# Two-layer graph network on a dense 2048-node adjacency with layer norm

A Trainium2 kernel in raw Bass, and a series of changes to it. Each change is traced through the code, then its result is given.

The sync engine streams `adj` through eight `stage` slots, and the tensor engine transposes the upper bf16 half of every entry into two `tmp` banks, from which the vector engine fills `adjT`. The tensor engine then counts later neighbours by matmul, the scalar engine turns the counts into bf16 weight bit patterns, and weighted sums of `sup` in `acc` give layer 0, followed by a layer norm into `x1`. Layer 1 multiplies `x1` by its weights, averages over neighbours with `adjT`, normalises and stores `outs`. Meanwhile `look` tests each entry for being 0 or 1; if any is not, `weighted` is positive and every engine except GpSimd enters a slower `general` branch that recomputes all 16 row tiles from `adj`. Everything is ordered by hand-written semaphores: `tmp_full` and `tmp_read` pass 39 bank fills, `looked` and `tmp_full` release `stage` slots, and `g_loaded`, `g_done`, `g_chain` and `g_stored` order the general branch.

## The inputs

The reference program's inputs, by name, type and shape:

~~~text
x: float32 [2048, 64]
adj: float32 [2048, 2048]
L0_gnn_weight: float32 [64, 64]
L0_gnn_bias: float32 [64]
L1_gnn_W: float32 [128, 64]
L1_gnn_b: float32 [64]
~~~

## The kernel

This version passes the check below.

~~~python
from contextlib import ExitStack
import concourse.bass as bass
from concourse import mybir
P = 128
N, D = 2048, 64
NB = N // P
PARTS = 3
PD = PARTS * D
CH = 512
RT = CH // P
PAIRS = N // (2 * CH)
QB = 4
UNITS = 2 * NB // QB
RING = 8
WRING = 4
LAG = 3
PT = 2 * RT
SECOND = NB
FINISH = SECOND + LAG + 1
TS = 256
NEIGH = 100
EXP1 = 128
LN_EPS = 1e-5
SS_MIN = 1e-24
GENERAL_STEPS = (12, 20)
SUP_SCALE = 2.0 ** (127 - NEIGH)
LAYER1 = [(0, 0), (0, 1), (1, 0), (0, 2), (0, 3), (1, 1), (0, 4), (1, 2), (0, 5), (1, 3), (1, 4), (1, 5)]
LAST = 1
ALU = mybir.AluOpType
ACT = mybir.ActivationFunctionType
AX_X = mybir.AxisListType.X
F32 = mybir.dt.float32
BF16 = mybir.dt.bfloat16
I16 = mybir.dt.int16
I32 = mybir.dt.int32
def build(nc, x, adj, w0, b0, w1, b1, out):
    with ExitStack() as ctx:
        def sb(name, shape, dt):
            return ctx.enter_context(nc.sbuf_tensor(name, shape, dt))
        def psum(name, shape, dt):
            return ctx.enter_context(nc.psum_tensor(name, shape, dt))
        def sem(name):
            return ctx.enter_context(nc.semaphore(name))
        stage = sb("stage", [P, RING, RT, QB * P], F32)
        adjT = sb("adjT", [P, NB, N], BF16)
        wts = sb("wts", [P, 2, WRING, CH], BF16)
        xs = sb("xs", [P, NB, D], F32)
        xb = sb("xb", [P, NB, D], F32)
        xT = sb("xT", [P, NB // 2, P], F32)
        sup32 = sb("sup32", [P, NB, D], F32)
        left32 = sb("left32", [P, NB, D], F32)
        sup = sb("sup", [P, NB, PD], BF16)
        x1 = sb("x1", [P, NB, D], F32)
        x1T = sb("x1T", [P, PT // 2, P], F32)
        yu = sb("yu", [P, NB, 2, D], F32)
        ysp = sb("ysp", [P, NB, PD + 2], BF16)
        suffix = sb("suffix", [P, P], BF16)
        rest = sb("rest", [P, P], BF16)
        ident16 = sb("ident16", [P, P], BF16)
        ident32 = sb("ident32", [P, P], F32)
        wd0 = sb("wd0", [P, 2, D], F32)
        wd1 = sb("wd1", [P, 2, 2, D], F32)
        b0row = sb("b0row", [P, D], F32)
        b1row = sb("b1row", [P, D], F32)
        t0 = sb("t0", [P, 2 * PT, D], F32)
        t1 = sb("t1", [P, 2 * PT, D], F32)
        t2 = sb("t2", [P, 2 * PT, D], F32)
        var = sb("var", [P, 2, 2 * PT], F32)
        root = sb("root", [P, 2, 2 * PT], F32)
        small = sb("small", [P, 4, 2 * PT], F32)
        outs = sb("outs", [P, NB, D], F32)
        verdict = sb("verdict", [P, CH * 2], BF16)
        odd = sb("odd", [P, SECOND * 2], F32)
        odd_sum = sb("odd_sum", [P, 1], F32)
        ones = sb("ones", [P, 1], F32)
        weighted = sb("weighted", [P, 1], I32)
        def over_stage(k):
            return stage[:, k, :, :].rearrange("p r n -> p (r n)")
        g_adj, g_keep, g_decay, g_wts, g_opT, g_least = (over_stage(k) for k in (0, 1, 2, 4, 5, 6))
        g_ends = stage[:, 3, 0, 0:1]
        g_decay1 = stage[:, 2:4, :, :].rearrange("p k r n -> p (k r n)")[:, 1:N + 1]
        g_y = over_stage(7)[:, 0:NB * (D + 2)].rearrange("p (t n) -> p t n", t=NB)
        g_sup = left32
        acc = psum("acc", [P, PT, TS], F32)
        tmp = psum("tmp", [P, 2, CH], F32)
        cnt = psum("cnt", [P, 2, CH], F32)
        agg = [cnt[:, :, :].rearrange("p b (h n) -> p (b h) n", h=2), acc[:, 0:RT, :], acc[:, RT:PT, :],
               tmp[:, :, :].rearrange("p b (h n) -> p (b h) n", h=2)]
        x_loaded = [sem(f"x_loaded{h}") for h in range(2)]
        w0_loaded = sem("w0_loaded")
        par_loaded = sem("par_loaded")
        adj_loaded = [sem(f"adj_loaded{i}") for i in range(RING)]
        wd_zeroed = sem("wd_zeroed")
        zeroed = sem("zeroed")
        ident32_ready = sem("ident32_ready")
        consts = sem("consts")
        xT_done = sem("xT_done")
        xT_ready = sem("xT_ready")
        sup_done = sem("sup_done")
        sup_steps = sem("sup_steps")
        sup_left = sem("sup_left")
        biased = sem("biased")
        scaled = sem("scaled")
        added = sem("added")
        squared = sem("squared")
        normed = sem("normed")
        summed = sem("summed")
        centred = sem("centred")
        spreads = sem("spreads")
        sup_ready = sem("sup_ready")
        tmp_full = sem("tmp_full")
        tmp_read = sem("tmp_read")
        cnt_done = [sem(f"cnt_done{i}") for i in range(2)]
        w_ready = [sem(f"w_ready{i}") for i in range(2)]
        w_used = [sem(f"w_used{i}") for i in range(2)]
        acc_read = sem("acc_read")
        x1_ready = sem("x1_ready")
        y_ready = sem("y_ready")
        diag_ready = sem("diag_ready")
        agg_done = sem("agg_done")
        chain = sem("chain")
        to_root = sem("to_root")
        rooted = sem("rooted")
        out_ready = sem("out_ready")
        looked = sem("looked")
        odd_ready = sem("odd_ready")
        weighted_ready = sem("weighted_ready")
        g_start = sem("g_start")
        g_loaded = sem("g_loaded")
        g_operand = sem("g_operand")
        g_turned = sem("g_turned")
        g_turned_read = sem("g_turned_read")
        g_product = sem("g_product")
        g_done = sem("g_done")
        g_chain = sem("g_chain")
        g_to_root = sem("g_to_root")
        g_rooted = sem("g_rooted")
        g_x1 = sem("g_x1")
        g_y_done = sem("g_y_done")
        g_stored = sem("g_stored")
        stored = sem("stored")
        groups = [(p, NB // 2 - 1 - k, c) for p in range(PAIRS) for k in range(NB // 2) for c in range(2)]
        fills = []
        for i, g in enumerate(groups):
            if i == FINISH + 5:
                fills += [("x1T", 0)]
            if i == FINISH + 6:
                fills += [("yu", 0, 0), ("yu", 0, 1)]
            fills.append(("adj", g))
        fills += [("x1T", 1), ("yu", 1, 0), ("yu", 1, 1)]
        fills += [("odd",)]
        number = {f: i for i, f in enumerate(fills)}
        def unit(p, bp, c):
            return p * UNITS + (NB // QB - 1 - bp // 2) * 2 + c
        def nth(p, b):
            return p * NB + NB - 1 - b
        x_v = x.rearrange("(t p) d -> p t d", p=P)
        out_v = out.rearrange("(t p) d -> p t d", p=P)
        adj_v = adj.rearrange("(c r p) (q n) -> c q p r n", r=RT, p=P, n=QB * P)
        block = ctx.enter_context(nc.Block())
        @block.sync
        def _(sp):
            for h in (1, 0):
                sp.dma_start(xs[:, h * PT:(h + 1) * PT, :], x_v[:, h * PT:(h + 1) * PT, :]).then_inc(x_loaded[h], 16)
            for p in range(PAIRS):
                for q in range(NB // QB):
                    for c in range(2):
                        u = p * UNITS + 2 * q + c
                        if u >= RING:
                            v = u - RING
                            old = (v // UNITS, 2 * (NB // QB - 1 - v % UNITS // 2), v % 2)
                            sp.wait_ge(tmp_full, number[("adj", old)] + 1)
                            sp.wait_ge(looked, groups.index(old) + 1)
                        sp.dma_start(stage[:, u % RING, :, :],
                                     adj_v[2 * p + c, NB // QB - 1 - q]).then_inc(adj_loaded[u % RING], 16)
            for g in range(2):
                sp.wait_ge(out_ready, g + 1)
                sp.dma_start(out_v[:, g * PT:(g + 1) * PT, :],
                             outs[:, g * PT:(g + 1) * PT, :]).then_inc(stored, 16)
            sp.wait_ge(stored, 32)
            sp.wait_ge(weighted_ready, 1)
            with sp.If(sp.value_load(weighted[0:1, 0:1]) > 0):
                sp.wait_ge(g_start, 1)
                for layer in range(2):
                    with sp.Fori(0, NB) as t:
                        n = t + layer * NB
                        sp.wait_ge(g_done, n + 1)
                        sp.dma_start(g_adj, adj[bass.ds(t * P, P), :]).then_inc(g_loaded, 16)
                        if layer == 1:
                            sp.wait_ge(g_done, n + 2)
                            sp.dma_start(out[bass.ds(t * P, P), :], outs[:, 0, :]).then_inc(g_stored, 16)
                sp.wait_ge(g_stored, 16 * (NB + 1))
        @block.gpsimd
        def _(pool):
            nc.gpsimd.memset(ident32[:], 0.0).then_inc(zeroed, 1)
            nc.gpsimd.memset(ident16[:], 0.0).then_inc(zeroed, 1)
            nc.gpsimd.memset(suffix[:], -float(EXP1)).then_inc(zeroed, 1)
            nc.gpsimd.memset(rest[:], -float(EXP1)).then_inc(zeroed, 1)
            def select(t, op, fill, s=1):
                return nc.gpsimd.affine_select(out=t[:, :], in_=t[:, :], compare_op=op, fill=fill, base=0,
                                               pattern=[[-s, P]], channel_multiplier=s)
            pool.wait_ge(zeroed, 4)
            select(ident32, ALU.not_equal, 1.0).then_inc(ident32_ready, 1)
            select(ident16, ALU.not_equal, 1.0).then_inc(consts, 1)
            pool.wait_ge(consts, 1)
            select(suffix, ALU.is_ge, 0.0).then_inc(consts, 1)
            select(rest, ALU.is_ge, 0.0, -1).then_inc(consts, 1)
            pool.wait_ge(consts, 3)
            select(suffix, ALU.not_equal, float(EXP1 * NEIGH)).then_inc(consts, 1)
            select(rest, ALU.not_equal, -float(EXP1 * (NEIGH + 1))).then_inc(consts, 1)
            nc.gpsimd.memset(ysp[:, :, PD:PD + 2], 1.0).then_inc(consts, 1)
            for p in range(PAIRS):
                for c in range(2):
                    pool.wait_ge(cnt_done[c], (p + 1) * NB)
                for b in range(p * PT, (p + 1) * PT):
                    d = adjT[:, b, b * P:(b + 1) * P]
                    nc.gpsimd.tensor_tensor(d, d, ident16[:, :], ALU.add).then_inc(diag_ready, 1)
                pool.wait_ge(tmp_read, number[("yu", p, 1)] + 1)
                u = yu[:, p * PT:(p + 1) * PT, 1, :]
                nc.gpsimd.tensor_tensor(u, u, b1row[:, :].unsqueeze(1).to_broadcast([P, PT, D]),
                                        ALU.add).then_inc(biased, 1)
            pool.wait_ge(biased, PAIRS)
            for g, step in LAYER1:
                v = slice(PT * g, PT * g + PT)
                if step == 0:
                    pool.wait_ge(scaled, g + 1)
                    nc.gpsimd.tensor_tensor(t0[:, v, :], t0[:, v, :], yu[:, v, 1, :], ALU.add).then_inc(added, 1)
                if step == 2 and g < LAST:
                    pool.wait_ge(normed, g + 1)
                    nc.gpsimd.tensor_tensor(t0[:, v, :], t0[:, v, :], x1[:, v, :], ALU.add).then_inc(summed, 1)
        @block.scalar
        def _(act):
            act.wait_ge(wd_zeroed, 2)
            for h in range(2):
                act.dma_start(wd0[h * D:(h + 1) * D, h, :], w0).then_inc(w0_loaded, 16)
            act.dma_start(b0row[:, :], b0.partition_broadcast(P)).then_inc(par_loaded, 16)
            act.dma_start(b1row[:, :], b1.partition_broadcast(P)).then_inc(par_loaded, 16)
            for h in range(2):
                act.dma_start(wd1[h * D:(h + 1) * D, h, 0, :], w1[D:2 * D, :]).then_inc(par_loaded, 16)
                act.dma_start(wd1[h * D:(h + 1) * D, h, 1, :], w1[0:D, :]).then_inc(par_loaded, 16)
            for k, h in enumerate((1, 0)):
                act.wait_ge(xT_done, k + 1)
                nc.scalar.copy(xT[:, 4 * h:4 * h + 4, :],
                               acc[:, 2 * h:2 * h + 2, :].rearrange("p a (b n) -> p (a b) n", n=P)).then_inc(xT_ready, 1)
            for k, h in enumerate((1, 0)):
                v = slice(h * PT, (h + 1) * PT)
                act.wait_ge(sup_done, k + 1)
                nc.scalar.activation(sup32[:, v, :], acc[:, 4 + 2 * h:6 + 2 * h, :].rearrange("p a (b d) -> p (a b) d", d=D),
                                     ACT.Copy, scale=SUP_SCALE).then_inc(sup_steps, 1)
                act.wait_ge(sup_steps, 3 * k + 1)
                nc.scalar.copy(sup[:, v, 0:D], sup32[:, v, :]).then_inc(sup_steps, 1)
                act.wait_ge(sup_left, k + 1)
                nc.scalar.copy(sup[:, v, D:2 * D], left32[:, v, :]).then_inc(sup_steps, 1)
            def take_root(n, k, v):
                act.wait_ge(to_root, n + 1)
                nc.scalar.activation(root[:, k, v], var[:, k, v], ACT.Sqrt).then_inc(rooted, 1)
            for p in range(PAIRS):
                for b in reversed(range(NB)):
                    for c in range(2):
                        n = nth(p, b)
                        act.wait_ge(cnt_done[c], n + 1)
                        if n >= WRING:
                            act.wait_ge(w_used[c], n - WRING + 1)
                        nc.scalar.activation(wts[:, c, b % WRING, :].bitcast(I16), cnt[:, c, :],
                                             ACT.Relu).then_inc(w_ready[c], 1)
                    if p == 1 and b == NB - 3 - LAG:
                        take_root(0, 0, slice(0, PT))
            take_root(1, 0, slice(0, PT))
            n = 2
            for g, step in LAYER1:
                v = slice(PT * g, PT * g + PT)
                if step == 0:
                    act.wait_ge(added, g + 1)
                    nc.scalar.activation(t1[:, v, :], t0[:, v, :], ACT.Relu).then_inc(squared, 1)
                    act.wait_ge(squared, 2 * g + 1)
                    nc.scalar.activation(t2[:, v, :], t1[:, v, :], ACT.Square).then_inc(squared, 1)
                if step == 1 or step == 4:
                    take_root(n, 1 if step == 1 else 0, v)
                    n += 1
                if step == 3:
                    act.wait_ge(centred, g + 1)
                    nc.scalar.activation(t1[:, v, :], t2[:, v, :], ACT.Square).then_inc(spreads, 1)
            act.wait_ge(weighted_ready, 1)
            with act.If(act.value_load(weighted[0:1, 0:1]) > 0):
                with act.Fori(0, 3 * NB) as n:
                    act.wait_ge(g_to_root, n + 1)
                    nc.scalar.activation(root[:, 0, 0:1], var[:, 0, 0:1], ACT.Sqrt).then_inc(g_rooted, 1)
        @block.vector
        def _(dve):
            steps = [0]
            def link(ins):
                steps[0] += 1
                ins.then_inc(chain, 1)
                dve.wait_ge(chain, steps[0])
            roots = [0]
            def tmp_bank(f):
                n = number[f]
                dve.wait_ge(tmp_full, n + 1)
                return tmp[:, n % 2, :]
            def spread(v):
                return v.unsqueeze(2).to_broadcast([P, v.shape[1], D])
            def inverse_root(k, v):
                roots[0] += 1
                dve.wait_ge(rooted, roots[0])
                y, h = small[:, 2, v], small[:, 3, v]
                link(nc.vector.reciprocal(y, root[:, k, v]))
                link(nc.vector.tensor_tensor(h, y, y, ALU.mult))
                link(nc.vector.scalar_tensor_tensor(out=h, in0=h, scalar=-0.5, in1=var[:, k, v],
                                                    op0=ALU.mult, op1=ALU.mult))
                link(nc.vector.scalar_tensor_tensor(out=h, in0=h, scalar=1.5, in1=y, op0=ALU.add, op1=ALU.mult))
                return spread(h)
            def center(v):
                link(nc.vector.reduce_sum(small[:, 0, v], t0[:, v, :], AX_X))
                link(nc.vector.scalar_tensor_tensor(out=t2[:, v, :], in0=spread(small[:, 0, v]), scalar=-1.0 / D,
                                                    in1=t0[:, v, :], op0=ALU.mult, op1=ALU.add))
            def variance(k, v):
                link(nc.vector.tensor_tensor(t1[:, v, :], t2[:, v, :], t2[:, v, :], ALU.mult))
                link(nc.vector.reduce_sum(small[:, 1, v], t1[:, v, :], AX_X))
                nc.vector.tensor_scalar(var[:, k, v], small[:, 1, v], 1.0 / D, LN_EPS,
                                        ALU.mult, ALU.add).then_inc(to_root, 1)
            def finish_layer0(p, step):
                v, w = slice(0, PT), slice(p * PT, (p + 1) * PT)
                if step == 0:
                    for c in range(2):
                        dve.wait_ge(w_used[c], (p + 1) * NB)
                        sums = acc[:, c * RT:(c + 1) * RT, 0:PD].rearrange("p t (k d) -> p t d k", k=PARTS)
                        nc.vector.reduce_sum(t0[:, c * RT:(c + 1) * RT, :], sums, AX_X).then_inc(acc_read, 1)
                if step == 1:
                    dve.wait_ge(acc_read, 2 * p + 2)
                    link(nc.vector.tensor_tensor(t0[:, v, :], t0[:, v, :], xb[:, w, :], ALU.add))
                    center(v)
                if step == 2:
                    variance(0, v)
                if step == 4:
                    r = inverse_root(0, v)
                    nc.vector.tensor_tensor(x1[:, w, :], t2[:, v, :], r, ALU.mult).then_inc(x1_ready, 1)
                if step == 5:
                    bank = tmp_bank(("x1T", p))
                    nc.vector.tensor_copy(x1T[:, :, :], bank.rearrange("p (k n) -> p k n", k=4)).then_inc(tmp_read, 1)
                if step == 6:
                    for h in range(2):
                        bank = tmp_bank(("yu", p, h))
                        t = p * PT + h * RT
                        nc.vector.tensor_copy(yu[:, t:t + RT, :, :],
                                              bank.rearrange("p (t s d) -> p t s d", t=RT, s=2)).then_inc(tmp_read, 1)
                    dve.wait_ge(tmp_read, number[("yu", p, 1)] + 1)
                if step == 7:
                    link(nc.vector.tensor_copy(ysp[:, w, 0:D], yu[:, w, 0, :]))
                    link(nc.vector.tensor_tensor(t0[:, v, :], yu[:, w, 0, :], ysp[:, w, 0:D], ALU.subtract))
                    link(nc.vector.tensor_copy(ysp[:, w, D:2 * D], t0[:, v, :]))
                    nc.vector.tensor_tensor(ysp[:, w, 2 * D:3 * D], t0[:, v, :], ysp[:, w, D:2 * D],
                                            ALU.subtract).then_inc(y_ready, 1)
            def look(i):
                if i > 0:
                    dve.wait_ge(looked, i)
                p, bp, c = groups[i]
                a = stage[:, unit(p, bp, c) % RING, 2 * (1 - bp % 2):2 * (1 - bp % 2) + 2, :]
                nc.vector.scalar_tensor_tensor(out=verdict[:, :].rearrange("p (r n) -> p r n", r=2), in0=a, scalar=1.0,
                                               in1=a, op0=ALU.is_equal, op1=ALU.not_equal,
                                               accum_out=odd[:, i:i + 1]).then_inc(looked, 1)
            nc.vector.memset(wd0[:], 0.0).then_inc(wd_zeroed, 1)
            nc.vector.memset(wd1[:], 0.0).then_inc(wd_zeroed, 1)
            for i, g in enumerate(groups):
                p, bp, c = g
                if i in (1, 3):
                    k = i // 2
                    v = slice((1 - k) * PT, (2 - k) * PT)
                    dve.wait_ge(sup_steps, 3 * k + 2)
                    nc.vector.tensor_tensor(left32[:, v, :], sup32[:, v, :], sup[:, v, 0:D],
                                            ALU.subtract).then_inc(sup_left, 1)
                    dve.wait_ge(sup_steps, 3 * k + 3)
                    nc.vector.tensor_tensor(sup[:, v, 2 * D:3 * D], left32[:, v, :], sup[:, v, D:2 * D],
                                            ALU.subtract).then_inc(sup_ready, 1)
                if i == 6:
                    dve.wait_ge(par_loaded, 16 * 6)
                    dve.wait_ge(x_loaded[0], 16)
                    dve.wait_ge(x_loaded[1], 16)
                    link(nc.vector.tensor_tensor(xb[:, :, :], xs[:, :, :],
                                                 b0row[:, :].unsqueeze(1).to_broadcast([P, NB, D]), ALU.add))
                if i >= FINISH:
                    finish_layer0(0, i - FINISH)
                bank = tmp_bank(("adj", g))
                i0 = (2 * p + c) * CH
                nc.vector.tensor_scalar(adjT[:, 2 * bp:2 * bp + 2, i0:i0 + CH],
                                        bank.bitcast(BF16).rearrange("p (k n) -> p k n", k=2), 0.0, None,
                                        ALU.not_equal).then_inc(tmp_read, 1)
                look(i)
            nc.vector.memset(ones[:, :], 1.0).then_inc(odd_ready, 1)
            dve.wait_ge(looked, len(groups))
            nc.vector.reduce_sum(odd_sum[:, :], odd[:, :], AX_X).then_inc(odd_ready, 1)
            for step in range(8):
                finish_layer0(1, step)
            bank = tmp_bank(("odd",))
            nc.vector.tensor_copy(weighted[0:1, :], bank[0:1, 0:1]).then_inc(tmp_read, 1)
            dve.wait_ge(tmp_read, len(fills))
            nc.vector.sem_inc(weighted_ready, 1)
            def layer1(g, step):
                v = slice(PT * g, PT * g + PT)
                a, b, c = t0[:, v, :], t1[:, v, :], t2[:, v, :]
                if step == 0:
                    for q in (2 * g, 2 * g + 1):
                        u = slice(RT * q, RT * q + RT)
                        dve.wait_ge(agg_done, q + 1)
                        nc.vector.tensor_scalar(small[:, 2, u], agg[q][:, :, PD], 1.0, None,
                                                ALU.max).then_inc(chain, 1)
                        nc.vector.reduce_sum(t0[:, u, :], agg[q][:, :, 0:PD].rearrange("p t (k d) -> p t d k", k=PARTS),
                                             AX_X).then_inc(chain, 1)
                    steps[0] += 4
                    dve.wait_ge(chain, steps[0])
                    link(nc.vector.reciprocal(small[:, 3, v], small[:, 2, v]))
                    nc.vector.tensor_tensor(a, a, spread(small[:, 3, v]), ALU.mult).then_inc(scaled, 1)
                if step == 1:
                    dve.wait_ge(squared, 2 * g + 2)
                    link(nc.vector.reduce_sum(small[:, 0, v], c, AX_X))
                    nc.vector.tensor_scalar(var[:, 1, v], small[:, 0, v], SS_MIN, None, ALU.max).then_inc(to_root, 1)
                if step == 2:
                    r = inverse_root(1, v)
                    nc.vector.tensor_tensor(a, b, r, ALU.mult).then_inc(normed, 1)
                if step == 3:
                    if g == LAST:
                        dve.wait_ge(normed, g + 1)
                        link(nc.vector.tensor_tensor(a, a, x1[:, v, :], ALU.add))
                    else:
                        dve.wait_ge(summed, g + 1)
                    link(nc.vector.reduce_sum(small[:, 0, v], a, AX_X))
                    nc.vector.scalar_tensor_tensor(out=c, in0=spread(small[:, 0, v]), scalar=-1.0 / D, in1=a,
                                                   op0=ALU.mult, op1=ALU.add).then_inc(centred, 1)
                if step == 4:
                    dve.wait_ge(spreads, g + 1)
                    link(nc.vector.reduce_sum(small[:, 1, v], b, AX_X))
                    nc.vector.tensor_scalar(var[:, 0, v], small[:, 1, v], 1.0 / D, LN_EPS,
                                            ALU.mult, ALU.add).then_inc(to_root, 1)
                if step == 5:
                    dve.wait_ge(centred, g + 1)
                    r = inverse_root(0, v)
                    nc.vector.tensor_tensor(outs[:, v, :], c, r, ALU.mult).then_inc(out_ready, 1)
            for g, step in LAYER1:
                layer1(g, step)
            def general(layer, t):
                n, k = t + layer * NB, [0]
                base = 1 + layer * GENERAL_STEPS[0] * NB
                def glink(ins):
                    k[0] += 1
                    ins.then_inc(g_chain, 1)
                    dve.wait_ge(g_chain, t * GENERAL_STEPS[layer] + (base + k[0]))
                def groot(m):
                    dve.wait_ge(g_rooted, m + 1)
                    y, h = small[:, 2, 0:1], small[:, 3, 0:1]
                    glink(nc.vector.reciprocal(y, root[:, 0, 0:1]))
                    glink(nc.vector.tensor_tensor(h, y, y, ALU.mult))
                    glink(nc.vector.scalar_tensor_tensor(out=h, in0=h, scalar=-0.5, in1=var[:, 0, 0:1],
                                                         op0=ALU.mult, op1=ALU.mult))
                    glink(nc.vector.scalar_tensor_tensor(out=h, in0=h, scalar=1.5, in1=y, op0=ALU.add, op1=ALU.mult))
                    return h
                def gnorm(m, dst, done):
                    glink(nc.vector.reduce_sum(small[:, 0, 0:1], a, AX_X))
                    glink(nc.vector.scalar_tensor_tensor(out=c, in0=small[:, 0, 0:1].to_broadcast([P, D]),
                                                         scalar=-1.0 / D, in1=a, op0=ALU.mult, op1=ALU.add))
                    glink(nc.vector.tensor_tensor(b, c, c, ALU.mult))
                    glink(nc.vector.reduce_sum(small[:, 1, 0:1], b, AX_X))
                    nc.vector.tensor_scalar(var[:, 0, 0:1], small[:, 1, 0:1], 1.0 / D, LN_EPS,
                                            ALU.mult, ALU.add).then_inc(g_to_root, 1)
                    r = groot(m)
                    if layer == 1:
                        dve.wait_ge(g_stored, t * 16 + 16)
                    nc.vector.tensor_scalar(dst, c, r, None, ALU.mult).then_inc(done, 1)
                a, b, c = t0[:, 0, :], t1[:, 0, :], t2[:, 0, :]
                dve.wait_ge(g_loaded, n * 16 + 16)
                if layer == 0:
                    glink(nc.vector.tensor_scalar(g_keep, g_adj, 0.0, 0.5, ALU.is_equal, ALU.max))
                    glink(nc.vector.tensor_tensor_scan(g_decay[:, ::-1], g_keep[:, ::-1], g_least, 1.0,
                                                       ALU.mult, ALU.max))
                    nc.vector.tensor_tensor(g_wts, g_decay1, g_decay, ALU.subtract).then_inc(g_operand, 1)
                else:
                    nc.vector.tensor_copy(g_wts, g_adj).then_inc(g_operand, 1)
                dve.wait_ge(g_turned, n + 1)
                nc.vector.tensor_copy(g_opT, acc[:, :, :].rearrange("p t n -> p (t n)")).then_inc(g_turned_read, 1)
                dve.wait_ge(g_product, n + 1)
                if layer == 0:
                    glink(nc.vector.tensor_tensor(a, tmp[:, 0, 0:D], xb[:, bass.ds(t, 1), :].rearrange("p t d -> p (t d)"),
                                                  ALU.add))
                    glink(nc.vector.tensor_copy(b, a))
                    gnorm(t, x1[:, bass.ds(t, 1), :].rearrange("p t d -> p (t d)"), g_done)
                else:
                    y = g_y[:, bass.ds(t, 1), 0:D].rearrange("p t d -> p (t d)")
                    u = yu[:, bass.ds(t, 1), 1, :].rearrange("p t d -> p (t d)")
                    glink(nc.vector.tensor_scalar(small[:, 2, 0:1], tmp[:, 0, D:D + 1], 1.0, 1.0, ALU.add, ALU.max))
                    glink(nc.vector.reciprocal(small[:, 3, 0:1], small[:, 2, 0:1]))
                    glink(nc.vector.tensor_tensor(a, tmp[:, 0, 0:D], y, ALU.add))
                    glink(nc.vector.scalar_tensor_tensor(out=a, in0=a, scalar=small[:, 3, 0:1], in1=u,
                                                         op0=ALU.mult, op1=ALU.add))
                    glink(nc.vector.tensor_scalar(a, a, 0.0, None, ALU.max))
                    glink(nc.vector.tensor_tensor(b, a, a, ALU.mult))
                    glink(nc.vector.reduce_sum(small[:, 0, 0:1], b, AX_X))
                    nc.vector.tensor_scalar(var[:, 0, 0:1], small[:, 0, 0:1], SS_MIN, None, ALU.max).then_inc(g_to_root, 1)
                    r = groot(t * 2 + NB)
                    glink(nc.vector.scalar_tensor_tensor(out=a, in0=a, scalar=r,
                                                         in1=x1[:, bass.ds(t, 1), :].rearrange("p t d -> p (t d)"),
                                                         op0=ALU.mult, op1=ALU.add))
                    gnorm(t * 2 + NB + 1, outs[:, 0, :], g_done)
                assert k[0] == GENERAL_STEPS[layer], k[0]
            dve.wait_ge(weighted_ready, 1)
            with dve.If(dve.value_load(weighted[0:1, 0:1]) > 0):
                dve.wait_ge(stored, 32)
                nc.vector.sem_inc(g_stored, 16)
                nc.vector.memset(g_least, 2.0 ** -NEIGH).then_inc(g_done, 1)
                nc.vector.tensor_scalar(g_sup[:, :, :], sup32[:, :, :], 2.0 / SUP_SCALE, None, ALU.mult).then_inc(g_chain, 1)
                nc.vector.memset(g_ends, 1.0).then_inc(g_start, 1)
                dve.wait_ge(g_start, 1)
                dve.wait_ge(g_done, 1)
                dve.wait_ge(g_chain, 1)
                with dve.Fori(0, NB) as t:
                    general(0, t)
                dve.wait_ge(g_x1, 1)
                nc.vector.tensor_copy(xT[:, :, :], acc[:, 0:RT, :].rearrange("p a (b n) -> p (a b) n", n=P)).then_inc(g_x1, 1)
                dve.wait_ge(g_x1, 3)
                yv = acc[:, :, :].rearrange("p k (t s d) -> p (k t) s d", t=2, s=2)
                nc.vector.tensor_copy(g_y[:, :, 0:D], yv[:, :, 0, :]).then_inc(g_y_done, 1)
                nc.vector.memset(g_y[:, :, D:D + 2], 1.0).then_inc(g_y_done, 1)
                nc.vector.tensor_tensor(yu[:, :, 1, :], yv[:, :, 1, :],
                                        b1row[:, :].unsqueeze(1).to_broadcast([P, NB, D]), ALU.add).then_inc(g_y_done, 1)
                dve.wait_ge(g_y_done, 3)
                with dve.Fori(0, NB) as t:
                    general(1, t)
        @block.tensor
        def _(pe):
            def tmp_bank(f):
                n = number[f]
                if n >= 2:
                    pe.wait_ge(tmp_read, n - 1)
                return tmp[:, n % 2, :]
            def transpose_adj(i):
                p, bp, c = groups[i]
                u = unit(p, bp, c)
                pe.wait_ge(adj_loaded[u % RING], 16 * (u // RING + 1))
                bank = tmp_bank(("adj", groups[i])).bitcast(BF16)
                halves = stage[:, u % RING, :, :].bitcast(BF16)
                for k in range(2):
                    for r in range(RT):
                        j0 = ((2 * bp + k) % QB) * P
                        last = nc.tensor.transpose(bank[:, k * CH + r * P:k * CH + (r + 1) * P],
                                                   halves[:, r, 2 * j0 + 1:2 * (j0 + P):2], ident16[:, :])
                last.then_inc(tmp_full, 1)
            def count(p, b, c):
                n = nth(p, b)
                i0 = (2 * p + c) * CH
                if n >= 1:
                    pe.wait_ge(w_ready[c], n)
                pe.wait_ge(tmp_read, number[("adj", (p, b // 2, c))] + 1)
                if b < NB - 1:
                    nc.tensor.matmul(cnt[:, c, :], rest[:, :], adjT[:, b + 1, i0:i0 + CH], start=False, stop=False,
                                     skip_group_check=True)
                nc.tensor.matmul(cnt[:, c, :], suffix[:, :], adjT[:, b, i0:i0 + CH], start=(b == NB - 1), stop=True,
                                 skip_group_check=True).then_inc(cnt_done[c], 1)
            def weigh(p, b, c):
                n = nth(p, b)
                pe.wait_ge(w_ready[c], n + 1)
                if p == 0 and b in (NB - 1, PT - 1):
                    pe.wait_ge(sup_ready, 1 if b >= PT else 2)
                if b == NB - 1 and p > 0:
                    pe.wait_ge(acc_read, 2 * (p - 1) + c + 1)
                for r in range(RT):
                    last = nc.tensor.matmul(acc[:, c * RT + r, 0:PD], wts[:, c, b % WRING, r * P:(r + 1) * P],
                                            sup[:, b, :], start=(b == NB - 1 and r % 2 == 0), stop=(b == 0),
                                            skip_group_check=True)
                last.then_inc(w_used[c], 1)
            def transpose_x1(p):
                pe.wait_ge(x1_ready, p + 1)
                bank = tmp_bank(("x1T", p))
                for k in range(4):
                    t = p * PT + 2 * k
                    last = nc.tensor.transpose(bank[:, k * P:(k + 1) * P],
                                               x1[:, t:t + 2, :].rearrange("p t d -> p (t d)"), ident32[:, :])
                last.then_inc(tmp_full, 1)
            def multiply_x1(p):
                pe.wait_ge(par_loaded, 16 * 6)
                pe.wait_ge(tmp_read, number[("x1T", p)] + 1)
                for h in range(2):
                    bank = tmp_bank(("yu", p, h))
                    for k in range(2):
                        last = nc.tensor.matmul(bank[:, k * TS:(k + 1) * TS], x1T[:, 2 * h + k, :],
                                                wd1[:, :, :, :].rearrange("p t s d -> p (t s d)"),
                                                start=True, stop=True)
                    last.then_inc(tmp_full, 1)
            def general(layer, t):
                n = t + layer * NB
                pe.wait_ge(g_operand, n + 1)
                for b in range(NB):
                    last = nc.tensor.transpose(acc[:, b // 2, (b % 2) * P:(b % 2 + 1) * P],
                                               g_wts[:, b * P:(b + 1) * P], ident32[:, :])
                last.then_inc(g_turned, 1)
                pe.wait_ge(g_turned_read, n + 1)
                for b in range(NB):
                    right, w = (g_sup, D) if layer == 0 else (g_y, D + 1)
                    last = nc.tensor.matmul(tmp[:, 0, 0:w], g_opT[:, b * P:(b + 1) * P], right[:, b, 0:w],
                                            start=(b == 0), stop=(b == NB - 1))
                last.then_inc(g_product, 1)
            def aggregate(g, half):
                for r in range(RT):
                    t = g * RT + r
                    for b in range(half * PT, half * PT + PT):
                        last = nc.tensor.matmul(agg[g][:, r, 0:PD + 1], adjT[:, b, t * P:(t + 1) * P],
                                                ysp[:, b, 0:PD + 1], start=(b == 0 and r % 2 == 0),
                                                stop=(b == NB - 1), skip_group_check=True)
                if half == 1:
                    last.then_inc(agg_done, 1)
            pe.wait_ge(ident32_ready, 1)
            for n, h in enumerate((1, 0)):
                pe.wait_ge(x_loaded[h], 16)
                for k in range(4):
                    t = h * PT + 2 * k
                    last = nc.tensor.transpose(acc[:, 2 * h + k // 2, (k % 2) * P:(k % 2 + 1) * P],
                                               xs[:, t:t + 2, :].rearrange("p t d -> p (t d)"), ident32[:, :])
                last.then_inc(xT_done, 1)
            pe.wait_ge(consts, 1)
            transpose_adj(0)
            pe.wait_ge(w0_loaded, 32)
            for n, h in enumerate((1, 0)):
                pe.wait_ge(xT_ready, n + 1)
                for k in range(4):
                    last = nc.tensor.matmul(acc[:, 4 + 2 * h + k // 2, (k % 2) * P:(k % 2 + 1) * P],
                                            xT[:, 4 * h + k, :], wd0[:, :, :].rearrange("p t d -> p (t d)"),
                                            start=True, stop=True)
                last.then_inc(sup_done, 1)
            transpose_adj(1)
            pe.wait_ge(consts, 6)
            blocks = [(p, b) for p in range(PAIRS) for b in reversed(range(NB))]
            for n, (p, b) in enumerate(blocks):
                for c in range(2):
                    count(p, b, c)
                    if n >= LAG:
                        weigh(*blocks[n - LAG], c)
                    if c == 0 and n + 2 < len(groups):
                        if n + 2 == FINISH + 5:
                            transpose_x1(0)
                        if n + 2 == FINISH + 6:
                            multiply_x1(0)
                        transpose_adj(n + 2)
            for n in range(len(blocks) - LAG, len(blocks)):
                weigh(*blocks[n], 0)
                weigh(*blocks[n], 1)
            pe.wait_ge(y_ready, 1)
            pe.wait_ge(diag_ready, PT)
            aggregate(0, 0)
            pe.wait_ge(acc_read, 2 * PAIRS)
            aggregate(1, 0)
            aggregate(2, 0)
            transpose_x1(1)
            multiply_x1(1)
            pe.wait_ge(odd_ready, 2)
            nc.tensor.matmul(tmp_bank(("odd",))[0:1, 0:1], odd_sum[:, :], ones[:, :], start=True,
                             stop=True).then_inc(tmp_full, 1)
            pe.wait_ge(tmp_read, len(fills))
            aggregate(3, 0)
            pe.wait_ge(y_ready, 2)
            pe.wait_ge(diag_ready, NB)
            for g in range(NB // RT):
                aggregate(g, 1)
            pe.wait_ge(weighted_ready, 1)
            with pe.If(pe.value_load(weighted[0:1, 0:1]) > 0):
                pe.wait_ge(g_start, 1)
                with pe.Fori(0, NB) as t:
                    general(0, t)
                pe.wait_ge(g_done, NB + 1)
                for k in range(NB // 2):
                    last = nc.tensor.transpose(acc[:, k // 2, (k % 2) * P:(k % 2 + 1) * P],
                                               x1[:, 2 * k:2 * k + 2, :].rearrange("p t d -> p (t d)"), ident32[:, :])
                last.then_inc(g_x1, 1)
                pe.wait_ge(g_x1, 2)
                for k in range(NB // 2):
                    last = nc.tensor.matmul(acc[:, k, :], xT[:, k, :], wd1[:, :, :, :].rearrange("p t s d -> p (t s d)"),
                                            start=True, stop=True)
                last.then_inc(g_x1, 1)
                pe.wait_ge(g_y_done, 3)
                with pe.Fori(0, NB) as t:
                    general(1, t)
_INS = ['x', 'adj', 'L0_gnn_weight', 'L0_gnn_bias', 'L1_gnn_W', 'L1_gnn_b']
_OUTS = [((N, D), 'float32')]
def kernel(**inputs):
    import numpy as _np
    import concourse.bacc as _bacc
    from concourse import mybir as _mybir
    from concourse.bass_utils import run_bass_kernel_spmd as _run
    nc = _bacc.Bacc("TRN2", target_bir_lowering=False, num_devices=1)
    arrays, args = {}, []
    for name in _INS:
        a = _np.ascontiguousarray(inputs[name])
        arrays[f"in_{name}_dram"] = a
        args.append(nc.dram_tensor(f"in_{name}_dram", a.shape, _mybir.dt.from_np(a.dtype), kind="ExternalInput").ap())
    for i, (shape, dtype) in enumerate(_OUTS):
        dt = _mybir.dt.from_np(_np.dtype(dtype))
        args.append(nc.dram_tensor(f"out_{i}_dram", shape, dt, kind="ExternalOutput").ap())
    build(nc, *args)
    r = _run(nc, [arrays], core_ids=[0])
    return r.results[0]["out_0_dram"]
~~~

## The check

Each version is built for the chip and then run in the instruction-level simulator with its race detector on. The run must end, and the outputs must be finite and agree with the reference within bounds. A version can fail by a data race (a PSUM bank conflict among them), a semaphore race, a deadlock, NaN or inf, wrong values, a read of memory that it has not written, or a refusal by the build. The simulator fills memory that was never written with NaN and refuses most reads of bytes that still belong to an earlier tile.

## Change 1, to the kernel above

~~~diff
--- before.py
+++ after.py
@@ -189,7 +189,7 @@
                         if layer == 1:
                             sp.wait_ge(g_done, n + 2)
                             sp.dma_start(out[bass.ds(t * P, P), :], outs[:, 0, :]).then_inc(g_stored, 16)
-                sp.wait_ge(g_stored, 16 * (NB + 1))
+                sp.wait_ge(g_stored, 16 * NB)
         @block.gpsimd
         def _(pool):
             nc.gpsimd.memset(ident32[:], 0.0).then_inc(zeroed, 1)
@@ -381,9 +381,8 @@
                     finish_layer0(0, i - FINISH)
                 bank = tmp_bank(("adj", g))
                 i0 = (2 * p + c) * CH
-                nc.vector.tensor_scalar(adjT[:, 2 * bp:2 * bp + 2, i0:i0 + CH],
-                                        bank.bitcast(BF16).rearrange("p (k n) -> p k n", k=2), 0.0, None,
-                                        ALU.not_equal).then_inc(tmp_read, 1)
+                nc.vector.tensor_copy(adjT[:, 2 * bp:2 * bp + 2, i0:i0 + CH],
+                                      bank.bitcast(BF16).rearrange("p (k n) -> p k n", k=2)).then_inc(tmp_read, 1)
                 look(i)
             nc.vector.memset(ones[:, :], 1.0).then_inc(odd_ready, 1)
             dve.wait_ge(looked, len(groups))
@@ -462,7 +461,7 @@
                                             ALU.mult, ALU.add).then_inc(g_to_root, 1)
                     r = groot(m)
                     if layer == 1:
-                        dve.wait_ge(g_stored, t * 16 + 16)
+                        dve.wait_ge(g_stored, t * 16)
                     nc.vector.tensor_scalar(dst, c, r, None, ALU.mult).then_inc(done, 1)
                 a, b, c = t0[:, 0, :], t1[:, 0, :], t2[:, 0, :]
                 dve.wait_ge(g_loaded, n * 16 + 16)
@@ -502,7 +501,6 @@
             dve.wait_ge(weighted_ready, 1)
             with dve.If(dve.value_load(weighted[0:1, 0:1]) > 0):
                 dve.wait_ge(stored, 32)
-                nc.vector.sem_inc(g_stored, 16)
                 nc.vector.memset(g_least, 2.0 ** -NEIGH).then_inc(g_done, 1)
                 nc.vector.tensor_scalar(g_sup[:, :, :], sup32[:, :, :], 2.0 / SUP_SCALE, None, ALU.mult).then_inc(g_chain, 1)
                 nc.vector.memset(g_ends, 1.0).then_inc(g_start, 1)
~~~

The change fills `adjT` with a `tensor_copy` of the transposed bank instead of a `not_equal` test, and drops the 16 that the vector engine added to `g_stored`, lowering both waits on it by 16. Two things are to be checked: whether `adjT` holds exactly 0 or 1 wherever the fast path's result is kept, and whether `outs[:, 0, :]` is rewritten only after its previous store has landed.

`transpose_adj` takes `halves[:, r, 2 * j0 + 1:2 * (j0 + P):2]`, the upper 16 bits of each fp32 entry. For 0.0 they are zero and for 1.0 they are 0x3F80, which is bf16 1.0. The Trainium skill's PSUM page says that a transpose writes its input dtype uncast, so `tensor_copy` moves exactly 0 or 1. For any other entry `look` computes `(a == 1.0) != a`, which is 1. Its 32 calls cover both halves of all 16 units, their sums reach `weighted`, and every engine except GpSimd enters the `general` branch, which reloads `adj` into `g_adj` and stores all 16 tiles again. The fast result is kept only where `adjT` is exact.

In layer 1 each store adds 16 to `g_stored`. Before writing `outs[:, 0, :]` for tile t the vector engine waits for `t * 16`, the count of t stores. Store t follows that write, so it cannot fill the count early. Tile 0 is covered by `dve.wait_ge(stored, 32)`. The last wait, `16 * NB`, is 256, all 16 stores.

Verdict: it passes the check.

Result: the version passed the check.

## Change 2, on top of change 1

~~~diff
--- before.py
+++ after.py
@@ -184,12 +184,13 @@
                 for layer in range(2):
                     with sp.Fori(0, NB) as t:
                         n = t + layer * NB
-                        sp.wait_ge(g_done, n + 1)
+                        with sp.If(n > 0):
+                            sp.wait_ge(g_done, n)
                         sp.dma_start(g_adj, adj[bass.ds(t * P, P), :]).then_inc(g_loaded, 16)
                         if layer == 1:
-                            sp.wait_ge(g_done, n + 2)
+                            sp.wait_ge(g_done, n + 1)
                             sp.dma_start(out[bass.ds(t * P, P), :], outs[:, 0, :]).then_inc(g_stored, 16)
-                sp.wait_ge(g_stored, 16 * NB)
+                            sp.wait_ge(g_stored, t * 16 + 16)
         @block.gpsimd
         def _(pool):
             nc.gpsimd.memset(ident32[:], 0.0).then_inc(zeroed, 1)
@@ -351,8 +352,6 @@
                     nc.vector.tensor_tensor(ysp[:, w, 2 * D:3 * D], t0[:, v, :], ysp[:, w, D:2 * D],
                                             ALU.subtract).then_inc(y_ready, 1)
             def look(i):
-                if i > 0:
-                    dve.wait_ge(looked, i)
                 p, bp, c = groups[i]
                 a = stage[:, unit(p, bp, c) % RING, 2 * (1 - bp % 2):2 * (1 - bp % 2) + 2, :]
                 nc.vector.scalar_tensor_tensor(out=verdict[:, :].rearrange("p (r n) -> p r n", r=2), in0=a, scalar=1.0,
@@ -437,7 +436,7 @@
                 layer1(g, step)
             def general(layer, t):
                 n, k = t + layer * NB, [0]
-                base = 1 + layer * GENERAL_STEPS[0] * NB
+                base = 2 + layer * (GENERAL_STEPS[0] * NB + 1)
                 def glink(ins):
                     k[0] += 1
                     ins.then_inc(g_chain, 1)
@@ -460,8 +459,6 @@
                     nc.vector.tensor_scalar(var[:, 0, 0:1], small[:, 1, 0:1], 1.0 / D, LN_EPS,
                                             ALU.mult, ALU.add).then_inc(g_to_root, 1)
                     r = groot(m)
-                    if layer == 1:
-                        dve.wait_ge(g_stored, t * 16)
                     nc.vector.tensor_scalar(dst, c, r, None, ALU.mult).then_inc(done, 1)
                 a, b, c = t0[:, 0, :], t1[:, 0, :], t2[:, 0, :]
                 dve.wait_ge(g_loaded, n * 16 + 16)
@@ -501,12 +498,11 @@
             dve.wait_ge(weighted_ready, 1)
             with dve.If(dve.value_load(weighted[0:1, 0:1]) > 0):
                 dve.wait_ge(stored, 32)
-                nc.vector.memset(g_least, 2.0 ** -NEIGH).then_inc(g_done, 1)
+                nc.vector.memset(g_least, 2.0 ** -NEIGH).then_inc(g_chain, 1)
                 nc.vector.tensor_scalar(g_sup[:, :, :], sup32[:, :, :], 2.0 / SUP_SCALE, None, ALU.mult).then_inc(g_chain, 1)
                 nc.vector.memset(g_ends, 1.0).then_inc(g_start, 1)
                 dve.wait_ge(g_start, 1)
-                dve.wait_ge(g_done, 1)
-                dve.wait_ge(g_chain, 1)
+                dve.wait_ge(g_chain, 2)
                 with dve.Fori(0, NB) as t:
                     general(0, t)
                 dve.wait_ge(g_x1, 1)
@@ -518,6 +514,7 @@
                 nc.vector.tensor_tensor(yu[:, :, 1, :], yv[:, :, 1, :],
                                         b1row[:, :].unsqueeze(1).to_broadcast([P, NB, D]), ALU.add).then_inc(g_y_done, 1)
                 dve.wait_ge(g_y_done, 3)
+                nc.vector.memset(t1[:, 0, :], 0.0).then_inc(g_chain, 1)
                 with dve.Fori(0, NB) as t:
                     general(1, t)
         @block.tensor
@@ -659,7 +656,7 @@
                 pe.wait_ge(g_start, 1)
                 with pe.Fori(0, NB) as t:
                     general(0, t)
-                pe.wait_ge(g_done, NB + 1)
+                pe.wait_ge(g_done, NB)
                 for k in range(NB // 2):
                     last = nc.tensor.transpose(acc[:, k // 2, (k % 2) * P:(k % 2 + 1) * P],
                                                x1[:, 2 * k:2 * k + 2, :].rearrange("p t d -> p (t d)"), ident32[:, :])
~~~

The change renumbers `g_done` and `g_chain`, adds a counted memset of `t1`, moves the `g_stored` wait into the sync loop, and removes the `looked` wait in `look`. Two things are to be checked: whether successive writes of `verdict` by `look` are ordered as the race detector requires, and whether every `g_done` and `g_chain` threshold equals the count its awaited instruction produces.

Every call of `look` writes all 1024 columns of `verdict`. Between calls 0 and 1 the `left32` subtraction adds to `sup_left`, the scalar engine waits for it and raises `sup_steps` to 3, and the vector engine waits for that 3. This puts call 1 behind call 0. Between calls 1 and 2 the only wait is in `tmp_bank`, for `tmp_full` of 3. The tensor engine makes that fill after `tmp_read` of 1, the copy of group 0, which is older than call 1. Nothing reaches back to call 1, and the Trainium skill's VectorE page says that the pipeline flush between Vector ops is no data-visibility fence. Call 2 therefore writes `verdict` unordered against call 1. A chip would lose no result, because `verdict` is scratch and each sum has its own column `odd[:, i:i + 1]`.

`g_chain` holds 2 before layer 0; 12 × 16 links and the `t1` memset make 195, the new `base`. Tile n raises `g_done` to n + 1, and 16 tiles meet `NB`. Those thresholds hold, but their lines come after the race.

Verdict: it fails with a data race.

Result: the version failed with a data race.

~~~text
RaceCondition: Single-core race (core 0)
WRITE(verdict) without proper synchronization with prior op WRITE(verdict) which is DVE instruction #8, but this WRITE is only synchronized with DVE instructions through #5.
Prior Instruction I-470 : DVE TensorScalarPtr out=[dt.bfloat16@verdict_set:[[1024, 128], [1, 1024]], dt.float32@odd_set+1:[[32, 128], [1, 1]]] in=[dt.float32@stage_set+2048:[[16384, 128], [1, 1024]], 1, dt.float32@stage_set+2048:[[16384, 128], [1, 1024]]] op0=AluOpType.is_equal reverse0=False op1=AluOpType.not_equal reverse1=False apply_transpose=False is_tensor_scalar_addr=False is_scalar_tensor_tensor=True is_tensor_tensor_scan=False negate_second_output=False  update:S[looked]++1
[cut]
~~~

## Change 3, on top of change 1

~~~diff
--- before.py
+++ after.py
@@ -189,7 +189,7 @@
                         if layer == 1:
                             sp.wait_ge(g_done, n + 2)
                             sp.dma_start(out[bass.ds(t * P, P), :], outs[:, 0, :]).then_inc(g_stored, 16)
-                sp.wait_ge(g_stored, 16 * NB)
+                            sp.wait_ge(g_stored, t * 16 + 16)
         @block.gpsimd
         def _(pool):
             nc.gpsimd.memset(ident32[:], 0.0).then_inc(zeroed, 1)
@@ -460,8 +460,6 @@
                     nc.vector.tensor_scalar(var[:, 0, 0:1], small[:, 1, 0:1], 1.0 / D, LN_EPS,
                                             ALU.mult, ALU.add).then_inc(g_to_root, 1)
                     r = groot(m)
-                    if layer == 1:
-                        dve.wait_ge(g_stored, t * 16)
                     nc.vector.tensor_scalar(dst, c, r, None, ALU.mult).then_inc(done, 1)
                 a, b, c = t0[:, 0, :], t1[:, 0, :], t2[:, 0, :]
                 dve.wait_ge(g_loaded, n * 16 + 16)
~~~

The change removes the vector engine's layer-1 wait on `g_stored` in `gnorm` and makes the sync engine wait for each store inside its loop. Two things are to be checked: whether `g_loaded` alone keeps the vector engine from rewriting `outs[:, 0, :]` before the previous store has landed, and whether the threshold `t * 16 + 16` is reached in every iteration, the last included.

In layer 1 the sync engine loads `g_adj` for tile t, waits for `g_done`, stores `outs[:, 0, :]`, and then waits for `g_stored` at `t * 16 + 16`. The load of tile t + 1 comes after that wait, so it is issued when store t has landed. `general(1, t + 1)` begins with `dve.wait_ge(g_loaded, n * 16 + 16)`, a count that includes this load. Each load follows the previous tile's `g_done`, so one load is in flight at a time and no other can fill the count. The write of `outs[:, 0, :]` stands later in the same call, behind store t. Tile 0's write is behind `dve.wait_ge(stored, 32)`.

Each store adds 16 and nothing else adds to `g_stored`, so store t brings it to 16(t + 1), the threshold. Store t itself needs `g_done` of n + 2 = t + 18: 1 from the `g_least` memset, 16 from layer 0 and t + 1 from layer 1, all produced without store t. The last iteration waits for 256, so all 16 tiles are in `out`.

Verdict: it passes the check.

Result: the version passed the check.

## Change 4, on top of change 3

~~~diff
--- before.py
+++ after.py
@@ -351,8 +351,6 @@
                     nc.vector.tensor_tensor(ysp[:, w, 2 * D:3 * D], t0[:, v, :], ysp[:, w, D:2 * D],
                                             ALU.subtract).then_inc(y_ready, 1)
             def look(i):
-                if i > 0:
-                    dve.wait_ge(looked, i)
                 p, bp, c = groups[i]
                 a = stage[:, unit(p, bp, c) % RING, 2 * (1 - bp % 2):2 * (1 - bp % 2) + 2, :]
                 nc.vector.scalar_tensor_tensor(out=verdict[:, :].rearrange("p (r n) -> p r n", r=2), in0=a, scalar=1.0,
@@ -460,6 +458,8 @@
                     nc.vector.tensor_scalar(var[:, 0, 0:1], small[:, 1, 0:1], 1.0 / D, LN_EPS,
                                             ALU.mult, ALU.add).then_inc(g_to_root, 1)
                     r = groot(m)
+                    if layer == 1:
+                        dve.wait_ge(g_stored, t * 16)
                     nc.vector.tensor_scalar(dst, c, r, None, ALU.mult).then_inc(done, 1)
                 a, b, c = t0[:, 0, :], t1[:, 0, :], t2[:, 0, :]
                 dve.wait_ge(g_loaded, n * 16 + 16)
~~~

The change removes the wait on `looked` at the start of `look` and restores the vector engine's layer-1 wait on `g_stored` in `gnorm`, at `t * 16`. Two things are to be checked: whether successive writes of `verdict` by `look` are ordered as the race detector requires, and whether the restored `g_stored` threshold is met in every iteration by stores already issued.

`look` names the same output, `verdict[:, :]`, in all 32 calls. Call 0 is followed at `i` = 1 by the `left32` subtraction; its `sup_left` releases the scalar engine's copy, which brings `sup_steps` to 3, and the vector engine waits for that 3 before call 1. So call 1 has a wait that lies after call 0. At `i` = 2 the vector engine waits only for `tmp_full` of 3. The tensor engine's fill for it waits for `tmp_read` of 1, which the copy of group 0 gave, before call 1 was even issued. Call 2 thus rewrites the 1024 columns with no wait that covers call 1, and the detector reports the two writes as unordered. On a chip this would do no harm: `verdict` is scratch and the sums go to separate columns of `odd`.

In the general branch the sync engine has already waited for 16t on `g_stored` before it issues load t, and the vector engine passes `g_loaded` for tile t first. The restored `t * 16` is therefore always met. It stands far behind the third call of `look`.

Verdict: it fails with a data race.

Result: the version failed with a data race.

~~~text
RaceCondition: Single-core race (core 0)
WRITE(verdict) without proper synchronization with prior op WRITE(verdict) which is DVE instruction #8, but this WRITE is only synchronized with DVE instructions through #5.
Prior Instruction I-465 : DVE TensorScalarPtr out=[dt.bfloat16@verdict_set:[[1024, 128], [1, 1024]], dt.float32@odd_set+1:[[32, 128], [1, 1]]] in=[dt.float32@stage_set+2048:[[16384, 128], [1, 1024]], 1, dt.float32@stage_set+2048:[[16384, 128], [1, 1024]]] op0=AluOpType.is_equal reverse0=False op1=AluOpType.not_equal reverse1=False apply_transpose=False is_tensor_scalar_addr=False is_scalar_tensor_tensor=True is_tensor_tensor_scan=False negate_second_output=False  update:S[looked]++1
[cut]
~~~

## Change 5, on top of change 1

~~~diff
--- before.py
+++ after.py
@@ -351,8 +351,6 @@
                     nc.vector.tensor_tensor(ysp[:, w, 2 * D:3 * D], t0[:, v, :], ysp[:, w, D:2 * D],
                                             ALU.subtract).then_inc(y_ready, 1)
             def look(i):
-                if i > 0:
-                    dve.wait_ge(looked, i)
                 p, bp, c = groups[i]
                 a = stage[:, unit(p, bp, c) % RING, 2 * (1 - bp % 2):2 * (1 - bp % 2) + 2, :]
                 nc.vector.scalar_tensor_tensor(out=verdict[:, :].rearrange("p (r n) -> p r n", r=2), in0=a, scalar=1.0,
~~~

The change removes the wait on `looked` at the start of `look`, so a call no longer waits for the previous call to finish. Two things are to be checked: whether successive writes of `verdict` on the vector engine are ordered as the race detector requires, and whether the remaining waits on `looked` still cover each reuse of `stage` and the reading of `odd`.

The vector engine's `scalar_tensor_tensor` in `look` writes the same 1024 columns of `verdict` at each call. Before call 1 it waits for `sup_steps` of 3, which the scalar engine raises only after `sup_left`, incremented by the `left32` subtraction that follows call 0. Call 0 is covered. Before call 2 it waits for `tmp_full` of 3. That fill uses bank 2 % 2 = 0, and the tensor engine waits there for `tmp_read` of 1, the copy of group 0, older than call 1. No semaphore brings back the completion of call 1. The Trainium skill's VectorE page says that the flush between two Vector ops is not a data-visibility fence, so call 2's write is unordered. A chip would not suffer, since `verdict` is scratch and each call's sum goes to its own `odd` column.

The reduction of `odd` waits for `looked` of 32, which takes all 32 calls. The first refill, unit 8, waits for `looked` of 3, so call 2 itself must finish first. The race at call 2 comes before either wait is released.

Verdict: it fails with a data race.

Result: the version failed with a data race.

~~~text
RaceCondition: Single-core race (core 0)
WRITE(verdict) without proper synchronization with prior op WRITE(verdict) which is DVE instruction #8, but this WRITE is only synchronized with DVE instructions through #5.
Prior Instruction I-461 : DVE TensorScalarPtr out=[dt.bfloat16@verdict_set:[[1024, 128], [1, 1024]], dt.float32@odd_set+1:[[32, 128], [1, 1]]] in=[dt.float32@stage_set+2048:[[16384, 128], [1, 1024]], 1, dt.float32@stage_set+2048:[[16384, 128], [1, 1024]]] op0=AluOpType.is_equal reverse0=False op1=AluOpType.not_equal reverse1=False apply_transpose=False is_tensor_scalar_addr=False is_scalar_tensor_tensor=True is_tensor_tensor_scan=False negate_second_output=False  update:S[looked]++1
[cut]
~~~

## Change 6, on top of change 3

~~~diff
--- before.py
+++ after.py
@@ -184,10 +184,11 @@
                 for layer in range(2):
                     with sp.Fori(0, NB) as t:
                         n = t + layer * NB
-                        sp.wait_ge(g_done, n + 1)
+                        with sp.If(n > 0):
+                            sp.wait_ge(g_done, n)
                         sp.dma_start(g_adj, adj[bass.ds(t * P, P), :]).then_inc(g_loaded, 16)
                         if layer == 1:
-                            sp.wait_ge(g_done, n + 2)
+                            sp.wait_ge(g_done, n + 1)
                             sp.dma_start(out[bass.ds(t * P, P), :], outs[:, 0, :]).then_inc(g_stored, 16)
                             sp.wait_ge(g_stored, t * 16 + 16)
         @block.gpsimd
@@ -437,7 +438,7 @@
                 layer1(g, step)
             def general(layer, t):
                 n, k = t + layer * NB, [0]
-                base = 1 + layer * GENERAL_STEPS[0] * NB
+                base = 2 + layer * (GENERAL_STEPS[0] * NB + 1)
                 def glink(ins):
                     k[0] += 1
                     ins.then_inc(g_chain, 1)
@@ -499,12 +500,11 @@
             dve.wait_ge(weighted_ready, 1)
             with dve.If(dve.value_load(weighted[0:1, 0:1]) > 0):
                 dve.wait_ge(stored, 32)
-                nc.vector.memset(g_least, 2.0 ** -NEIGH).then_inc(g_done, 1)
+                nc.vector.memset(g_least, 2.0 ** -NEIGH).then_inc(g_chain, 1)
                 nc.vector.tensor_scalar(g_sup[:, :, :], sup32[:, :, :], 2.0 / SUP_SCALE, None, ALU.mult).then_inc(g_chain, 1)
                 nc.vector.memset(g_ends, 1.0).then_inc(g_start, 1)
                 dve.wait_ge(g_start, 1)
-                dve.wait_ge(g_done, 1)
-                dve.wait_ge(g_chain, 1)
+                dve.wait_ge(g_chain, 2)
                 with dve.Fori(0, NB) as t:
                     general(0, t)
                 dve.wait_ge(g_x1, 1)
@@ -516,6 +516,7 @@
                 nc.vector.tensor_tensor(yu[:, :, 1, :], yv[:, :, 1, :],
                                         b1row[:, :].unsqueeze(1).to_broadcast([P, NB, D]), ALU.add).then_inc(g_y_done, 1)
                 dve.wait_ge(g_y_done, 3)
+                nc.vector.memset(t1[:, 0, :], 0.0).then_inc(g_chain, 1)
                 with dve.Fori(0, NB) as t:
                     general(1, t)
         @block.tensor
@@ -657,7 +658,7 @@
                 pe.wait_ge(g_start, 1)
                 with pe.Fori(0, NB) as t:
                     general(0, t)
-                pe.wait_ge(g_done, NB + 1)
+                pe.wait_ge(g_done, NB)
                 for k in range(NB // 2):
                     last = nc.tensor.transpose(acc[:, k // 2, (k % 2) * P:(k % 2 + 1) * P],
                                                x1[:, 2 * k:2 * k + 2, :].rearrange("p t d -> p (t d)"), ident32[:, :])
~~~

The change moves the `g_least` memset's increment from `g_done` to `g_chain`, lowers the `g_done` waits by one with a guard on `n`, and adds a counted memset of `t1` before layer 1. Two things are to be checked: whether each `g_adj` load still follows the last read of the previous tile, and whether `base` in `general` matches the increments of `g_chain` at each link of both layers.

Tile n's last read of `g_adj` is the `g_keep` test in layer 0, which a `glink` wait follows, and the copy to `g_wts` in layer 1, whose `g_operand` leads through the tensor engine to `g_turned`, for which the vector engine waits. The increment of `g_done` comes after either. With the memset gone from it, `g_done` equals the tiles finished. Load n waits for n, so tile n - 1 is finished; load 0 waits for `g_start`, which follows `weighted_ready` and so every fast-path read of `stage`. The store waits for n + 1, which includes its own tile, and the tensor engine's 16 covers all of `x1`.

Before layer 0, `g_chain` gets one from `g_least` and one from `g_sup`, the 2 that is awaited and the `base`. Layer 0 makes 2 + 2 + 8 = 12 links a tile, 192 in all, giving 194. The `t1` memset makes 195, and `base` for layer 1 is 2 + 192 + 1 = 195. Its 20 links a tile match `t * GENERAL_STEPS[layer]`, so each threshold needs exactly the increments up to its own link.

Verdict: it passes the check.

Result: the version passed the check.
